# A change to a kernel

A Trainium2 kernel in raw Bass. Each change is traced through the code before it is run; then its result is given, and at the end why.

## The inputs

The reference program's inputs, by name, type and shape:

~~~text
x: float32 [2, 256, 64, 64]
L0_conv_w_qkv: float32 [768, 256]
L0_conv_w_proj: float32 [256, 256]
L1_conv_g_w: float32 [256, 256]
L1_conv_g_b: float32 [256]
L1_conv_theta_w: float32 [64, 64]
L1_conv_theta_b: float32 [64]
L1_conv_phi_w: float32 [64, 192]
L1_conv_phi_b: float32 [64]
L1_conv_W_w: float32 [256, 256]
L1_conv_W_b: float32 [256]
L1_conv_bn_gamma: float32 [256]
L1_conv_bn_beta: float32 [256]
L1_conv_bn_mean: float32 [256]
L1_conv_bn_var: float32 [256]
~~~

## The kernel

This version passes the check below. Parts that the changes do not touch are left out, as marked.

~~~python
from collections import namedtuple
from contextlib import ExitStack
import concourse.bass as bass
from concourse import mybir
ALU = mybir.AluOpType
ACT = mybir.ActivationFunctionType
AX = mybir.AxisListType
F32 = mybir.dt.float32
F16 = mybir.dt.float16
BF16 = mybir.dt.bfloat16
I32 = mybir.dt.int32
B, C, H, W = 2, 256, 64, 64
N = H * W
CT = C // 128
HEADS, D = 8, 32
G = 4
NG = HEADS // G
CH = 512
NC = N // CH
JT = N // 128
CM = C // 4
M = N // 4
MT = M // 128
LP = G * CH // 128
EPS = 1e-5
QS = 16.0
MW = 1024.0
MW1 = 256.0
SCORE1 = 1.0 / (QS * QS)
PS = 1024.0
WS = 256.0
YS = 1.0 / (QS * WS)
LIMIT = 60.0
SCORE = 1.0 / (QS * QS * float(D) ** 0.5)
GROUP = 3
RING = 24
SUM_D = [2, 6, 9, 13, 16, 20, 23, 27]
SUM_V = [j for j in range(JT) if j not in SUM_D]
ADDS = len(SUM_V) - 1
UNITS = NC * JT * G
GROUPS = -(-UNITS // GROUP)
def group_size(k):
    return min(GROUP, UNITS - k * GROUP)
def exps_through(c, j):
    return ((c * JT + j) * G + G - 1) // GROUP + 1
def adds_through(j):
    return max(1, sum(1 for t in SUM_V if t <= j) - 1)
def halves_by(k):
    if k == GROUPS - 1:
        return 2 * NC * JT
    halves = min(k * GROUP // 2, 2 * (min((k + 1) * GROUP, UNITS) // G))
    return halves - (halves % (2 * JT) in (1, 2 * JT - 1))
BY_DMA = [3, 4, 5, 6]
BY_PE = [c for c in range(NC) if c not in BY_DMA]
BUFFERS = range(4)
TERMS = [(0, 0), (0, 1), (1, 0)]
SIDES = [("g", c, k) for c in range(NC) for k in range(CT)] + [("gt", m, 0) for m in range(MT)]
SIDES.insert(16, ("turn", 0, 0))
TURNED = SIDES.index(("turn", 0, 0))
FIRST = 3
SIDES_AT = [[] for _ in range(JT)]
for _s in range(FIRST, len(SIDES)):
    SIDES_AT[(_s - FIRST) * (JT - 1) // (len(SIDES) - FIRST)].append(_s)
assert SUM_V[:2] == [0, 1] and RING % GROUP == 0 and RING % G == 0
Part = namedtuple("Part", "tensor tensor_end scalar vector vector_end gpsimd sync sems signals")
KB = 1024
def conv_seq(nc, x, wqkv, wproj, gw, tw, pw, ww, vectors, biases, out, r_dram, r1_dram):
    x_v = x.rearrange("b (t p) n -> b p t n", p=128)
    out_v = out.rearrange("b (t p) n -> b p t n", p=128)
    with ExitStack() as root:
        used = {}
        def unique(name):
            used[name] = used.get(name, 0) + 1
            return name if used[name] == 1 else f"{name}_{used[name]}"
        def sb(ctx, name, shape, dt=F32):
            return ctx.enter_context(nc.sbuf_tensor(unique(name), shape, dt))
        def sem(ctx, name):
            return ctx.enter_context(nc.semaphore(unique(name)))
        scores6 = root.enter_context(nc.psum_tensor("scores6", [128, 6 * CH], F32))
        bank = [scores6[:, i * 3 * CH:(i + 1) * 3 * CH] for i in range(2)]
        psOL = root.enter_context(nc.psum_tensor("psOL", [128, 2 * CH], F32))
        psO, psL = psOL[:, 0:CH], psOL[:, CH:2 * CH]
        def slot(i):
            return scores6[:, (i % 6) * CH:(i % 6 + 1) * CH]
        wq = [sb(root, f"wq_{n}", [128, CT, 3 * C], F16) for n in ("hi", "lo")]
        wp_sb = sb(root, "wp_sb", [128, CT, C])
        cw = [sb(root, f"cw_{n}", [128, CT, CM + CM + C], F16) for n in ("hi", "lo")]
        col = sb(root, "col", [128, CT, 8])
        tb_sb = sb(root, "tb_sb", [CM, 2])
        sA = sb(root, "sA", [128, CT, 4])
        ident = sb(root, "ident", [128, 128])
        ones = sb(root, "ones", [128, D])
        spread = sb(root, "spread", [64, 128])
        X = sb(root, "X", [128, CT, N])
        O = sb(root, "O", [128, CT, N])
        heads = sb(root, "heads", [128, 128], BF16)
        worst = sb(root, "worst", [1, B * NG + 1])
        safe = sb(root, "safe", [1, 1], I32)
        L = sb(root, "L", [128, CH])
        Ls = sb(root, "Ls", [128, NG, NC, LP])
        bound = sb(root, "bound", [128, 4])
        arena = sb(root, "arena", [128, 32 * KB])
        def view(at, shape, dt=F32):
            size = 4 if dt == F32 else 2
            flat = arena[:, at // 4:(at + size * shape[0] * shape[1] * shape[2]) // 4]
            flat = flat if dt == F32 else flat.bitcast(dt)
            return flat.rearrange("p (a b c) -> p a b c", b=shape[1], c=shape[2])
        SECOND_AT = 48 * KB
        RING_AT = 56 * KB
        LATE = 82 * KB
        SUMS_AT = RING_AT + 2 * KB * RING
        KS = view(0, (1, G, N), F16)[:, 0]
        QS2 = [view(32 * KB + 4 * KB * k, (1, G, CH), F16)[:, 0] for k in range(2)]
        V = view(40 * KB, (1, JT, G * D))[:, 0]
        Xl = view(RING_AT, (1, CT, N), F16)[:, 0]
        sq = [view(RING_AT + 16 * KB + 2 * KB * k, (1, 2, CH), BF16)[:, 0] for k in range(2)]
        most = view(RING_AT + 20 * KB, (1, 2, CH), BF16)[:, 0]
        top = view(RING_AT + 22 * KB, (1, 1, CH), BF16)[:, 0, 0]
        staged = [view(RING_AT + 24 * KB + 4 * KB * k, (2, 2, CH), F16) for k in range(2)]
        Xh = view(RING_AT + 32 * KB, (1, CT, N), F16)[:, 0]
        P = view(RING_AT, (1, RING, CH))[:, 0]
        acc = [view(SUMS_AT + 8 * KB * k, (1, G, CH))[:, 0] for k in range(2)]
        accD = view(SUMS_AT + 16 * KB, (1, G, CH))[:, 0]
        wq32 = view(SUMS_AT, (1, CT, 3 * C))[:, 0]
        cw32 = view(SUMS_AT + 8 * KB, (1, CT, CM + CM + C))[:, 0]
        q_dram = nc.dram_tensor("q_parts", (2, 128, N), F16, kind="Internal").ap()
        tw_sb, pw_sb, gw_sb = cw32[:, 0, 0:CM], cw32[:, :, CM:2 * CM], cw32[:, :, 2 * CM:]
        s_wq = sem(root, "s_wq")
        s_wqs = sem(root, "s_wqs")
        s_w = sem(root, "s_w")
        s_zero = sem(root, "s_zero")
        s_sp = sem(root, "s_sp")
        s_id = sem(root, "s_id")
        s_hd = sem(root, "s_hd")
        s_cw = sem(root, "s_cw")
        s_sq0 = sem(root, "s_sq0")
        s_bn = sem(root, "s_bn")
        s_clean = sem(root, "s_clean")
        s_past = sem(root, "s_past")
        s_x = [sem(root, f"s_x{c}") for c in range(NC)]
        loads = [(wp_sb[:], wproj.rearrange("(t p) o -> p t o", p=128)),
                 (gw_sb, gw.rearrange("(t p) o -> p t o", p=128)),
                 (col[:, :, 0:6], vectors.rearrange("(t p) k -> p t k", p=128)),
                 (tb_sb[:], biases)]
        small = [(tw_sb[0:CM, :], tw), (pw_sb[CM:128, 0, :], pw[0:128 - CM, :]),
                 (pw_sb[:, 1, :], pw[128 - CM:, :])]
        LOADED = 16 * (len(loads) + len(small))
        SPREAD = 2 + 16 * 2 * G
        once = [s_wq, s_wqs, s_w, s_zero, s_sp, s_id, s_hd, s_cw, s_sq0, s_bn, s_clean, s_past] + s_x
        def load_x(sp, b, c):
            cs = slice(c * CH, (c + 1) * CH)
            sp.dma_start(X[:, :, cs], x_v[b, :, :, cs]).then_inc(s_x[c], 16)
        def end_phase(sems):
            with nc.Block() as block:
                @block.gpsimd
                def _(pool):
                    for s in sems[0::5]:
                        pool.sem_clear(s)
                @block.vector
                def _(dve):
                    for s in sems[1::5]:
                        dve.sem_clear(s)
                @block.scalar
                def _(act):
                    for s in sems[2::5]:
                        act.sem_clear(s)
                @block.tensor
                def _(pe):
                    for s in sems[3::5]:
                        pe.sem_clear(s)
                @block.sync
                def _(sp):
                    for s in sems[4::5]:
                        sp.sem_clear(s)
        def keep_busy(bank, times):
            for _ in range(times):
                nc.tensor.matmul(bank, wq[0][:, 0, 0:128], wq[0][:, 0, 0:CH], start=True, stop=True)
        def sync_setup(sp):
            sp.dma_start(wq32, wqkv.rearrange("(t p) o -> p t o", p=128)).then_inc(s_wq, 16)
            for c in range(3):
                load_x(sp, 0, c)
            for dst, src in loads:
                sp.dma_start(dst, src).then_inc(s_w, 16)
            sp.wait_ge(s_zero, 2)
            for dst, src in small:
                sp.dma_start(dst, src).then_inc(s_w, 16)
            for c in range(3, NC):
                load_x(sp, 0, c)
            sp.wait_ge(s_sp, 2)
            for r in range(2 * G):
                g, h = divmod(r, G)
                sp.dma_start(spread[32 * g + h:32 * g + h + 1, h * D:(h + 1) * D], ones[0:1, :]).then_inc(s_sp, 16)
        def gpsimd_setup(pool):
            nc.gpsimd.memset(ident[:], 0.0).then_inc(s_id, 1)
            pool.wait_ge(s_id, 1)
            nc.gpsimd.affine_select(out=ident[:], in_=ident[:], compare_op=ALU.not_equal, fill=1.0,
                                    base=0, pattern=[[-1, 128]], channel_multiplier=1).then_inc(s_id, 1)
        def vector_setup(dve):
            nc.vector.memset(cw32[:, :, 0:CM], 0.0).then_inc(s_zero, 1)
            nc.vector.memset(pw_sb[:, 0, :], 0.0).then_inc(s_zero, 1)
            nc.vector.memset(ones[:], 1.0).then_inc(s_sp, 1)
            nc.vector.memset(spread[:], 0.0).then_inc(s_sp, 1)
            nc.vector.memset(heads[:], 0.0).then_inc(s_hd, 1)
            dve.wait_ge(s_hd, 1)
            for h in range(G):
                last = nc.vector.memset(heads[h * D:(h + 1) * D, h * D:(h + 1) * D], 1.0)
            last.then_inc(s_hd, 1)
            dve.wait_ge(s_wqs, 1)
            nc.vector.scalar_tensor_tensor(out=wq[1][:], in0=wq32, scalar=WS, in1=wq[0][:],
                                           op0=ALU.mult, op1=ALU.subtract).then_inc(s_wqs, 1)
        def scalar_setup(act):
            act.wait_ge(s_wq, 16)
            nc.scalar.activation(wq[0][:], wq32, ACT.Copy, scale=WS).then_inc(s_wqs, 1)
        def scalar_weights(act):
            act.wait_ge(s_w, LOADED)
            nc.scalar.activation(cw[0][:], cw32, ACT.Copy, scale=WS).then_inc(s_cw, 1)
        def scalar_deviation(act):
            act.wait_ge(s_bn, 2)
            nc.scalar.activation(sA[:, :, 0], sA[:, :, 1], ACT.Sqrt).then_inc(s_sq0, 1)
        def vector_weights(dve):
            dve.wait_ge(s_w, LOADED)
            nc.vector.tensor_scalar(sA[:, :, 0], col[:, :, 5], EPS, None, ALU.add).then_inc(s_bn, 1)
            dve.wait_ge(s_bn, 1)
            nc.vector.reciprocal(sA[:, :, 1], sA[:, :, 0]).then_inc(s_bn, 1)
            dve.wait_ge(s_cw, 1)
            nc.vector.scalar_tensor_tensor(out=cw[1][:], in0=cw32, scalar=WS, in1=cw[0][:],
                                           op0=ALU.mult, op1=ALU.subtract).then_inc(s_cw, 1)
        def vector_deviation(dve):
            dve.wait_ge(s_sq0, 1)
            nc.vector.tensor_tensor(sA[:, :, 1], sA[:, :, 0], col[:, :, 2], ALU.mult).then_inc(s_bn, 1)
            nc.vector.tensor_tensor(col[:, :, 6], col[:, :, 1], col[:, :, 4], ALU.subtract).then_inc(s_bn, 1)
            dve.wait_ge(s_bn, 4)
            nc.vector.tensor_tensor(col[:, :, 7], col[:, :, 6], sA[:, :, 1], ALU.mult).then_inc(s_bn, 1)
            dve.wait_ge(s_bn, 5)
            nc.vector.tensor_tensor(sA[:, :, 2], col[:, :, 7], col[:, :, 3], ALU.add).then_inc(s_bn, 1)
            nc.vector.tensor_scalar(sA[:, :, 3], sA[:, :, 1], 1.0 / (PS * QS), None, ALU.mult).then_inc(s_bn, 1)
            dve.wait_ge(s_bn, 7)
        def projection(g):
            s_mm = sem(root, f"s_mm_{g}")
            s_ev = sem(root, f"s_ev_{g}")
            s_hi = sem(root, f"s_hi_{g}")
            s_xh = sem(root, f"s_xh_{g}")
            s_xl = sem(root, f"s_xl_{g}")
            s_sq = sem(root, f"s_sqr_{g}")
            s_nx = sem(root, f"s_nx_{g}")
            s_vm = sem(root, f"s_vm_{g}")
            s_ve = sem(root, f"s_ve_{g}")
            s_st = [sem(root, f"s_stacked{k}_{g}") for k in range(2)]
            def stacked(c):
                return 16 * (1 + 6 * G + (1 + 3 * G) * (c // 2))
            def both_units(c):
                return scores6[:, 3 * c % 6 * CH:(3 * c % 6 + 2) * CH].rearrange("p (k n) -> p k n", n=CH)
            def tensor(pe, between):
                def unit(c, k):
                    w = 3 * c + k
                    if w >= 6:
# ... lines 257 to 287 left out
            def scalar(act, loaded, room, q_free):
                def high(c):
                    cs = slice(c * CH, (c + 1) * CH)
                    if loaded:
                        act.wait_ge(s_x[c], loaded)
                    nc.scalar.activation(Xh[:, :, cs], X[:, :, cs], ACT.Copy, scale=QS).then_inc(s_xh, 1)
# ... lines 294 to 296 left out
                for c in range(NC):
# ... lines 298 to 302 left out
                    if c >= 2:
                        act.wait_ge(s_st[c % 2], stacked(c - 2))
                    nc.scalar.activation(staged[c % 2][:, :, 0, :], both_units(c), ACT.Copy, scale=1.0 / WS
                                         ).then_inc(s_hi, 1)
# ... lines 307 to 314 left out
                def largest(c):
                    dve.wait_ge(s_sq, c + 1)
                    if c >= 2:
                        dve.wait_ge(s_nx, c - 1)
                    nc.vector.tensor_tensor(most, most if c >= 2 else sq[0], sq[c % 2], ALU.max).then_inc(s_nx, 1)
                def low(c):
                    cs = slice(c * CH, (c + 1) * CH)
                    dve.wait_ge(s_xh, c + 1)
                    nc.vector.scalar_tensor_tensor(out=Xl[:, :, cs], in0=X[:, :, cs], scalar=QS, in1=Xh[:, :, cs],
                                                   op0=ALU.mult, op1=ALU.subtract).then_inc(s_xl, 1)
# ... lines 325 to 339 left out
            def sync(sp):
                for c in range(NC):
                    cs = slice(c * CH, (c + 1) * CH)
                    sp.wait_ge(s_ev, c + 1)
                    for h in range(G):
                        heads_rows = slice(h * D, (h + 1) * D)
                        for r, part in enumerate((0, 0, 1)):
                            sp.dma_start(KS[r * D:(r + 1) * D, h, cs], staged[c % 2][heads_rows, 1, part, :]
                                         ).then_inc(s_st[c % 2], 16)
                        if c < 2:
                            for r, part in enumerate((0, 1, 0)):
                                sp.dma_start(QS2[c][r * D:(r + 1) * D, h, :], staged[c][heads_rows, 0, part, :]
                                             ).then_inc(s_st[c], 16)
                    sp.dma_start(q_dram[:, :, cs].rearrange("s p n -> p s n"), staged[c % 2][:, 0, :, :]
                                 ).then_inc(s_st[c % 2], 16)
            sems = [s_mm, s_ev, s_hi, s_xh, s_xl, s_sq, s_nx, s_vm, s_ve] + s_st
            signals = dict(ev=s_ev, ve=s_ve, nx=s_nx, st=s_st, stacked=stacked)
            return Part(tensor, None, scalar, vector, None, None, sync, sems, signals)
        def attention(g, ready_for, ahead):
            s_ev, s_ve, s_nx, s_st, stacked = (ready_for.signals[n] for n in ("ev", "ve", "nx", "st", "stacked"))
            s_dma = [sem(root, f"s_dma{k}_{g}") for k in range(2)]
            s_ready = sem(root, f"s_ready_{g}")
# ... lines 362 to 374 left out
            def both(c):
                return (psO, psL)[c % 2]
            def sums_of_acc(pe, c):
                pe.wait_ge(s_add, (c + 1) * ADDS)
                for h in range(G):
                    last = nc.tensor.matmul(both(c)[h * D:(h + 1) * D, :], ones[:], acc[c % 2][:, h, :],
                                            start=False, stop=True)
                last.then_inc(s_sum, 1)
            def sums_of_dma(pe, c):
                pe.wait_ge(s_o_free, c + 1)
                for k in range(2):
                    pe.wait_ge(s_dma[k], 16 * len(SUM_D) * (c + 1))
                for h in range(G):
                    last = nc.tensor.matmul(both(c)[h * D:(h + 1) * D, :], ones[:], accD[:, h, :],
                                            start=True, stop=False)
                last.then_inc(s_sum, 1)
            def tensor(pe, free):
                def scores(k):
                    for i in range(group_size(k)):
                        n, h = divmod(k * GROUP + i, G)
                        c, j = divmod(n, JT)
                        if h == 0 and c == 0 and j % 4 == 0:
                            pe.wait_ge(s_st[j // 4 % 2], stacked(j // 4))
                        if h == 0 and j == 0 and c == 1:
                            pe.wait_ge(s_st[1], stacked(1))
                        if h == 0 and j == 0 and c >= 2:
                            pe.wait_ge(s_q[c % 2], 48 * (c // 2))
# ... lines 402 to 453 left out
            def tensor_end(pe):
                sums_of_dma(pe, NC - 1)
                sums_of_acc(pe, NC - 1)
            def slot_free(act, m):
                c, j = divmod(m, JT)
                act.wait_ge(s_pv, m + 1)
                if j in SUM_D:
                    for k in range(2):
                        act.wait_ge(s_dma[k], 16 * (c * len(SUM_D) + SUM_D.index(j) + 1))
                else:
                    act.wait_ge(s_add, c * ADDS + adds_through(j))
            def room(act):
                for m in range(NC * JT - RING // G, NC * JT - RING // G + 2):
                    slot_free(act, m)
            def scalar(act):
                for k in range(GROUPS):
# ... lines 470 to 473 left out
                    if u == 12:
                        for c in (NC - 2, NC - 1):
                            act.wait_ge(s_st[c % 2], stacked(c))
                    for m in range(u, u + size):
                        if m % G == 0 and m >= RING:
# ... lines 479 to 482 left out
            def output_out(dve, c):
                dve.wait_ge(s_pv, (c + 1) * JT)
                nc.vector.tensor_copy(O[:, g, c * CH:(c + 1) * CH], both(c)).then_inc(s_o_free, 1)
            def sums_out(dve, c):
                dve.wait_ge(s_sum, (c + 1) * 2)
                if c:
                    dve.wait_ge(s_out, 16 * c)
                elif ahead:
                    dve.wait_ge(ahead.signals["out"], 16 * NC)
                nc.vector.tensor_copy(L[:], both(c)).then_inc(s_l_free, 1)
            def vector(dve, at, room):
# ... lines 494 to 525 left out
            def vector_end(dve):
                sums_out(dve, NC - 1)
            def gpsimd(pool, clean):
                for c in range(NC):
# ... lines 530 to 532 left out
                    for i, j in enumerate(SUM_D):
                        for k in range(2):
# ... lines 535 to 538 left out
                            if i == 0:
                                if c:
                                    pool.wait_ge(s_sum, c * 2 - 1)
                                elif ahead:
                                    pool.wait_ge(ahead.signals["sum"], NC * 2 - 1)
                                nc.gpsimd.dma_start(dst, src).then_inc(s_dma[k], 16)
                            else:
# ... lines 546 to 550 left out
            def sync(sp, b, following=None):
                for c in range(NC):
                    if c == NC - 1:
                        sp.wait_ge(s_r, 16 * (NC - 1))
                    if c == NC - 1 and following:
                        sp.wait_ge(s_ready, GROUPS)
                        following(sp)
                    sp.wait_ge(s_l_free, c + 1)
                    sp.dma_start(Ls[:, g, c:c + 1, :], L[0:128:D, :]).then_inc(s_out, 16)
                    if c + 2 < NC:
                        cs = slice((c + 2) * CH, (c + 3) * CH)
                        sp.wait_ge(s_ready, exps_through(c, JT - 1))
                        sp.wait_ge(s_st[c % 2], stacked(c + 2))
                        for r, part in enumerate((0, 1, 0)):
                            sp.dma_start(QS2[c % 2][r * D:(r + 1) * D, :, :],
                                         q_dram[part, :, cs].rearrange("(h d) n -> d h n", d=D)
                                         ).then_inc(s_q[c % 2], 16)
                    if c < NC - 1:
                        sp.wait_ge(s_inv, c + 1)
                        sp.dma_start(r_dram[b, g * G:(g + 1) * G, c * CH:(c + 1) * CH], Ls[:, g, c:c + 1, :]
                                     ).then_inc(s_r, 16)
            sems = [s_ready, s_exp, s_pv, s_add, s_sum, s_o_free, s_l_free, s_out, s_inv, s_r, s_b, s_tr] + s_dma + s_q
            signals = dict(out=s_out, sum=s_sum, ready=s_ready, exp=s_exp, l_free=s_l_free, r=s_r, room=room)
            return Part(tensor, tensor_end, scalar, vector, vector_end, gpsimd, sync, sems, signals)
        def second_layer(behind, homes):
            R1 = view(0, (1, 1, N))[:, 0, 0]
# ... lines 577 to 595 left out
            TA = view(LATE, (1, 1, N), F16)[:, 0, 0]
            TB = view(LATE + 8 * KB, (1, 1, N), F16)[:, 0, 0]
            PA = view(LATE + 16 * KB, (1, 1, M), F16)[:, 0, 0]
            PB = view(LATE + 18 * KB, (1, 1, M), F16)[:, 0, 0]
# ... lines 600 to 646 left out
            ROWS = [0, 1, NC - 1, NC]
            q = CH // 4
            SZ = [3, 3, 2]
            NE = len(SZ)
            HALF = JT // 2
            def rows_of(c):
                return 0 if c < ROWS[1] else 1 if c < ROWS[2] else 2
            def two_banks(i):
                k = (i + 1) % 3
                return scores6[:, k * 2 * CH:(k + 1) * 2 * CH]
            def spread_to(c):
                return psOL if c else scores6[:, 4 * CH:6 * CH]
            def side_bank(s):
                return (psO, psL)[s % 2]
            def gpsimd(pool, b, clean):
                if b is not None:
                    pool.wait_ge(behind.signals["sum"], NC * 2)
                nc.gpsimd.memset(TB[CM:128, :].bitcast(F32), 0.0).then_inc(s_pad, 1)
                nc.gpsimd.memset(PB[CM:128, :].bitcast(F32), 0.0).then_inc(s_pad, 1)
# ... lines 666 to 680 left out
            def tensor(pe, b, between):
                def broadcast(c):
                    pe.wait_ge(s_rc[rows_of(c)], 16 * NG)
                    if c:
                        pe.wait_ge(s_norm, BY_PE[BY_PE.index(c) - 1] + 1)
                    if c == 1 and between:
                        pe.wait_ge(behind.signals["l_free"], NC)
                    for g in range(NG):
                        rows = slice(32 * g, 32 * g + G)
                        last = nc.tensor.matmul(spread_to(c)[:, g * CH:(g + 1) * CH], spread[rows, :],
                                                Rr[rows, c * CH:(c + 1) * CH], start=True, stop=True)
                    last.then_inc(s_bc, 1)
                def project(c, t):
                    u = CT * c + t
                    pe.wait_ge(s_norm, c + 1)
                    if u >= 4:
                        pe.wait_ge(s_ev, u - 3)
                    for k in range(CT):
                        last = nc.tensor.matmul(slot(u % 4), wp_sb[:, k, t * 128:(t + 1) * 128],
                                                O[:, k, c * CH:(c + 1) * CH], start=(k == 0), stop=(k == CT - 1))
                    last.then_inc(s_mm, 1)
                def theta_phi(c):
                    pe.wait_ge(s_yl, CT * c + CT)
                    if c >= 2:
                        pe.wait_ge(s_th, c - 1)
                        pe.wait_ge(s_pool, c - 1)
                    terms = [(w[:, t, 0:2 * CM], y[:, t, c * CH:(c + 1) * CH]) for t in range(CT)
                             for w, y in ((cw[0], Yh), (cw[1], Yh), (cw[0], Yl))]
                    for n, (w, y) in enumerate(terms):
                        last = nc.tensor.matmul(slot(4 + c % 2), w, y, start=(n == 0), stop=(n == len(terms) - 1))
                    last.then_inc(s_tp, 1)
# ... lines 712 to 736 left out
                if between:
                    pe.wait_ge(behind.signals["exp"], GROUPS)
                broadcast(0)
                if between:
# ... lines 741 to 743 left out
                for c in range(NC):
                    if c + 1 in BY_PE:
                        broadcast(c + 1)
                    for t in range(CT):
                        project(c, t)
                    if c:
                        theta_phi(c - 1)
# ... lines 751 to 779 left out
                def scores(c, p, k):
                    o = NE * p + k
                    for r in range(SZ[k]):
                        m = slice((3 * k + r) * 128, (3 * k + r + 1) * 128)
                        dst = bank[o % 2][:, r * CH:(r + 1) * CH]
                        nc.tensor.matmul(dst, PA[:, m], TA[:, bass.ds(c * CH, CH)], start=True, stop=False)
                        last = nc.tensor.matmul(dst, PB[:, m], TB[:, bass.ds(c * CH, CH)],
                                                start=False, stop=True)
                    last.then_inc(s_s, 1)
# ... lines 789 to 800 left out
                def step(c, p, go_on):
                    for k in range(NE):
                        if go_on:
                            pe.wait_ge(s_e, c * NE + k + 2)
                            scores(c + 1, 1 - p, k)
                        if k >= 1:
                            output(c, p, k - 1)
# ... lines 808 to 828 left out
                def high(u):
                    c, t = divmod(u, CT)
                    act.wait_ge(s_ev, u + 1)
                    nc.scalar.activation(Yh[:, t, c * CH:(c + 1) * CH], X[:, t, c * CH:(c + 1) * CH],
                                         ACT.Copy, scale=QS).then_inc(s_yh, 1)
                def theta(c):
                    act.wait_ge(s_tp, c + 1)
                    if c >= 2:
                        act.wait_ge(s_lo, c - 1)
                    nc.scalar.activation(th[:, c % 2, :], slot(4 + c % 2)[0:CM, :], ACT.Identity,
                                         bias=tb_sb[:, 0:1], scale=YS).then_inc(s_th, 1)
                def theta_high(c):
                    act.wait_ge(s_th, c + 1)
                    for rows in (TA, TB):
                        nc.scalar.activation(rows[0:CM, c * CH:(c + 1) * CH], th[:, c % 2, :], ACT.Copy,
                                             scale=QS).then_inc(s_hi, 1)
                def phi_high(k):
                    ks = slice(k * M // 2, (k + 1) * M // 2)
                    act.wait_ge(s_ph, (k + 1) * NC // 2)
                    for rows in (slice(0, CM), slice(CM, 128)):
                        nc.scalar.activation(PA[rows, ks], ph[:, ks], ACT.Copy, scale=QS).then_inc(s_pa, 1)
# ... lines 850 to 864 left out
                def exp_of(i):
                    act.wait_ge(s_mb, i + 1)
                    if i >= 2:
                        act.wait_ge(s_e0, i - 1)
                    nc.scalar.activation(junk[:, i % 2, :], two_banks(i), ACT.Exp, bias=stat[:, 0, i:i + 1],
                                         scale=SCORE1, accum_out=l1[:, i:i + 1]).then_inc(s_e0, 1)
# ... lines 871 to 911 left out
                def normalise(c):
                    cs = slice(c * CH, (c + 1) * CH)
                    if c in BY_PE:
                        dve.wait_ge(s_bc, BY_PE.index(c) + 1)
                        inverse = spread_to(c).rearrange("p (g n) -> p g n", n=CH)
                    else:
                        turn, k = divmod(BY_DMA.index(c), len(BUFFERS))
                        dve.wait_ge(s_rb[k], 16 * NG * (turn + 1))
                        inverse = Rb[k]
                    nc.vector.tensor_tensor(O[:, :, cs], O[:, :, cs], inverse, ALU.mult).then_inc(s_norm, 1)
                def residual(u):
                    c, t = divmod(u, CT)
                    cs = slice(c * CH, (c + 1) * CH)
                    dve.wait_ge(s_mm, u + 1)
                    nc.vector.tensor_tensor(X[:, t, cs], X[:, t, cs], slot(u % 4), ALU.add).then_inc(s_ev, 1)
                def low(u):
                    c, t = divmod(u, CT)
                    cs = slice(c * CH, (c + 1) * CH)
                    dve.wait_ge(s_yh, u + 1)
                    nc.vector.scalar_tensor_tensor(out=Yl[:, t, cs], in0=X[:, t, cs], scalar=QS,
                                                   in1=Yh[:, t, cs], op0=ALU.mult, op1=ALU.subtract
                                                   ).then_inc(s_yl, 1)
                def largest(dst, src):
                    return nc.vector.tensor_reduce(
                        dst.rearrange("p (a b) -> p a b", b=W // 2),
                        src.rearrange("p (a u b v) -> p a b u v", u=2, v=2, b=W // 2), AX.XY, ALU.max)
                def phi_pool(c):
                    dve.wait_ge(s_tp, c + 1)
                    largest(keys[:, c % 2, :], slot(4 + c % 2)[CM:128, :]).then_inc(s_pool, 1)
                def phi(c):
                    dve.wait_ge(s_pool, c + 1)
                    nc.vector.tensor_scalar(ph[:, c * q:(c + 1) * q], keys[:, c % 2, :], YS, tb_sb[:, 1:2],
                                            ALU.mult, ALU.add).then_inc(s_ph, 1)
                def phi_low(k):
                    ks = slice(k * M // 2, (k + 1) * M // 2)
                    dve.wait_ge(s_pa, 2 * k + 1)
                    nc.vector.scalar_tensor_tensor(out=PB[0:CM, ks], in0=ph[:, ks], scalar=QS, in1=PA[0:CM, ks],
                                                   op0=ALU.mult, op1=ALU.subtract).then_inc(s_pb, 1)
                def theta_low(c):
                    cs = slice(c * CH, (c + 1) * CH)
                    dve.wait_ge(s_hi, 2 * c + 1)
                    nc.vector.scalar_tensor_tensor(out=TA[CM:128, cs], in0=th[:, c % 2, :], scalar=QS,
                                                   in1=TA[0:CM, cs], op0=ALU.mult, op1=ALU.subtract
                                                   ).then_inc(s_lo, 1)
# ... lines 956 to 969 left out
                def values_of(s):
                    kind, x, k = SIDES[s]
                    if kind == "g":
                        dve.wait_ge(s_free, s + 1)
                        nc.vector.tensor_scalar(Gp[:, k, x * q:(x + 1) * q], pooled[:, s % 2, :], YS,
                                                col[:, k, 0:1], ALU.mult, ALU.add).then_inc(s_gp, 1)
# ... lines 976 to 1013 left out
                side_out(2)
                values_of(2)
                for i in range(JT):
                    for s in SIDES_AT[i]:
                        side_out(s)
                    dve.wait_ge(s_s0, i + 1)
                    nc.vector.tensor_reduce(mx[:, i:i + 1], two_banks(i), AX.X, ALU.max).then_inc(s_mx, 1)
                    for s in SIDES_AT[i]:
                        values_of(s)
                dve.wait_ge(s_e0, JT)
                nc.vector.reciprocal(stat[:, 1, :], l1[:]).then_inc(s_n, 1)
                dve.wait_ge(s_tr, 1)
                nc.vector.tensor_copy(m16T[:, 1, :], psL[0:HALF, 0:128]).then_inc(s_t, 1)
                dve.wait_ge(s_tr, 2)
                nc.vector.tensor_copy(sumT[:], psO[0:JT, 0:128]).then_inc(s_t, 1)
                def lows(c, p):
                    for k in range(NE):
                        ms = slice(3 * k, 3 * k + SZ[k])
                        dve.wait_ge(s_h, c * NE + k + 1)
                        nc.vector.scalar_tensor_tensor(
                            out=Pl[:, p, ms, :], in0=P32[:, p, ms, :], scalar=PS, in1=Ph[:, p, ms, :],
                            op0=ALU.mult, op1=ALU.subtract).then_inc(s_l, 1)
                if b == 0:
                    vector_deviation(dve)
                lows(0, 0)
                dve.wait_ge(s_r1, 32)
                lows(1, 1)
                results(dve, 0)
                with dve.Fori(0, NC // 2 - 1) as i:
                    lows(2 * i + 2, 0)
                    results(dve, 2 * i + 1)
                    lows(2 * i + 3, 1)
                    results(dve, 2 * i + 2)
            def vector_end(dve):
                results(dve, NC - 1)
            def spread_rows(sp, dram, n):
                c, k = BY_DMA[n], n % len(BUFFERS)
                cs = slice(c * CH, (c + 1) * CH)
                for g in range(NG):
                    sp.dma_start(Rb[k][:, g, :], r_dram[dram, g * G:(g + 1) * G, cs].unsqueeze(1)
                                 .broadcast_to([G, D, CH])).then_inc(s_rb[k], 16)
            def sync(sp, b, dram, following):
                def rows(k):
                    cs = slice(ROWS[k] * CH, ROWS[k + 1] * CH)
                    for g in range(NG):
                        sp.dma_start(Rr[32 * g:32 * g + G, cs], r_dram[dram, g * G:(g + 1) * G, cs]).then_inc(s_rc[k], 16)
                if b is not None:
                    sp.wait_ge(behind.signals["l_free"], NC)
                for n in BUFFERS:
                    spread_rows(sp, dram, n)
                sp.wait_ge(s_rec, 1)
                for g in range(NG):
                    sp.dma_start(r_dram[dram, g * G:(g + 1) * G, N - CH:N], Ls[:, g, NC - 1, :]).then_inc(s_back, 16)
                sp.wait_ge(s_back, 16 * NG)
                rows(2)
                for n in range(len(BUFFERS), len(BY_DMA)):
                    sp.wait_ge(s_norm, BY_DMA[n - len(BUFFERS)] + 1)
                    spread_rows(sp, dram, n)
                sp.dma_start(ww_sb, ww.rearrange("(t p) o -> p t o", p=128)).then_inc(s_ww, 16)
                sp.wait_ge(s_ww, 16)
                sp.wait_ge(s_free, TURNED + 1)
                sp.dma_start(TB[CM:CM + 1, 0:N // 2], m16T[:, 0, :]).then_inc(s_row, 16)
                sp.wait_ge(s_t, 1)
                sp.dma_start(TB[CM:CM + 1, N // 2:N], m16T[:, 1, :]).then_inc(s_row, 16)
                sp.wait_ge(s_t, 2)
                sp.dma_start(r1_dram[dram, 0:1, :].rearrange("a (i n) -> (a i) n", n=128), sumT).then_inc(s_r1, 16)
                sp.wait_ge(s_r1, 16)
                sp.dma_start(R1, r1_dram[dram, 0:1, :].broadcast_to([128, N])).then_inc(s_r1, 16)
                sp.wait_ge(s_row, 32)
                for c in range(NC):
                    for t in range(CT):
                        sp.wait_ge(s_res, c * 2 + t + 1)
                        sp.dma_start(out_v[dram, :, t, c * CH:(c + 1) * CH], res[:, t, :]).then_inc(s_st, 16)
                    if following is not None:
                        load_x(sp, following, c)
                sp.wait_ge(s_st, 16 * (CT * NC + 1))
            def rows_ahead(sp, dram):
                for k in range(2):
                    cs = slice(ROWS[k] * CH, ROWS[k + 1] * CH)
                    for g in range(NG):
                        sp.dma_start(Rr[32 * g:32 * g + G, cs], r_dram[dram, g * G:(g + 1) * G, cs]).then_inc(s_rc[k], 16)
            sems = [s_ww, s_back, s_rec, s_bc, s_norm, s_mm, s_ev, s_yh, s_yl, s_pad, s_tp, s_th, s_hi, s_lo, s_pool, s_ph,
                    s_pa, s_pb, s_side, s_free, s_gp, s_gh, s_s0, s_mx, s_m16, s_mb, s_e0, s_n, s_tr, s_t, s_row, s_r1,
                    s_s, s_e, s_h, s_l, s_y, s_yf, s_res, s_st] + s_rc + s_rb
            signals = dict(rows=rows_ahead, yf=s_yf, st=s_st)
            return Part(tensor, None, scalar, vector, vector_end, gpsimd, sync, sems, signals)
        project = [projection(g) for g in range(NG)]
        attend = []
        for g in range(NG):
            attend.append(attention(g, project[g], attend[-1] if attend else None))
        layer1 = second_layer(attend[-1], [a.signals["out"] for a in attend])
        first_sems = [s for p in project + attend for s in p.sems]
        def clean_first(pool):
            for s in first_sems:
                pool.sem_clear(s)
            pool.sem_inc(s_clean, 1)
        def clean_second(pool):
            for s in layer1.sems:
                pool.sem_clear(s)
            pool.sem_inc(s_clean, 1)
        CLEAN = 2
        with nc.Block() as block:
            @block.tensor
            def _(pe):
                pe.wait_ge(s_hd, 2)
                pe.wait_ge(s_wqs, 2)
                for b in range(B):
                    if b:
                        pe.wait_ge(s_clean, CLEAN * b - 1)
                        pe.sem_inc(s_past, 1)
                    project[0].tensor(pe, None)
                    attend[0].tensor(pe, (layer1.signals["yf"], CT * NC + 2) if b else None)
                    project[1].tensor(pe, attend[0].tensor_end)
                    attend[1].tensor(pe, (attend[0].signals["l_free"], NC))
                    if b:
                        pe.wait_ge(s_clean, CLEAN * b)
                        pe.sem_inc(s_past, 1)
                    layer1.tensor(pe, b, attend[1].tensor_end)
            @block.scalar
            def _(act):
                scalar_setup(act)
                for b in range(B):
                    if b:
                        act.wait_ge(s_clean, CLEAN * b - 1)
                        act.sem_inc(s_past, 1)
                    project[0].scalar(act, 16 * (b + 1), None, (layer1.signals["yf"], CT * NC + 2) if b else None)
                    if b == 0:
                        scalar_weights(act)
                    attend[0].scalar(act)
                    project[1].scalar(act, None, attend[0].signals["room"], None)
                    attend[1].scalar(act)
                    if b:
                        act.wait_ge(s_clean, CLEAN * b)
                        act.sem_inc(s_past, 1)
                    layer1.scalar(act, b)
            @block.vector
            def _(dve):
                vector_setup(dve)
                for b in range(B):
                    if b:
                        dve.wait_ge(s_clean, CLEAN * b - 1)
                        dve.sem_inc(s_past, 1)
                    project[0].vector(dve, layer1.vector_end if b else None)
                    if b == 0:
                        vector_weights(dve)
                    attend[0].vector(dve, NG * b, (layer1.signals["st"], 16 * (CT * NC + 1)) if b else None)
                    project[1].vector(dve, attend[0].vector_end)
                    attend[1].vector(dve, NG * b + 1, None)
                    if b:
                        dve.wait_ge(s_clean, CLEAN * b)
                        dve.sem_inc(s_past, 1)
                    layer1.vector(dve, b, attend[1].vector_end)
                layer1.vector_end(dve)
                nc.vector.tensor_reduce(worst[:, B * NG:B * NG + 1], worst[:, 0:B * NG], AX.X, ALU.max).then_inc(s_bn, 1)
                dve.wait_ge(s_bn, 8)
                nc.vector.tensor_scalar(safe[:], worst[:, B * NG:B * NG + 1], (LIMIT / SCORE) ** 2, None, ALU.is_le
                                        ).then_inc(s_bn, 1)
                dve.wait_ge(s_bn, 9)
            @block.gpsimd
            def _(pool):
                gpsimd_setup(pool)
                for b in range(B):
                    attend[0].gpsimd(pool, clean_second if b else None)
                    attend[1].gpsimd(pool, None)
                    layer1.gpsimd(pool, b, clean_first if b + 1 < B else None)
            @block.sync
            def _(sp):
                sync_setup(sp)
                for b in range(B):
                    if b:
                        sp.wait_ge(s_clean, CLEAN * b - 1)
                        sp.sem_inc(s_past, 1)
                    project[0].sync(sp)
                    attend[0].sync(sp, b)
                    if b:
                        sp.wait_ge(s_clean, CLEAN * b)
                        sp.sem_inc(s_past, 1)
                    project[1].sync(sp)
                    attend[1].sync(sp, b, lambda sp: layer1.signals["rows"](sp, b))
                    layer1.sync(sp, b, b, b + 1 if b + 1 < B else None)
        end_phase(once + first_sems + layer1.sems)
        def general(b):
            with ExitStack():
                for g in range(NG):
                    with nc.Block() as block:
                        @block.tensor
                        def _(pe):
                            project[g].tensor(pe, None)
                        @block.scalar
                        def _(act):
                            project[g].scalar(act, 16 if g == 0 else None, None, None)
                        @block.vector
                        def _(dve):
                            project[g].vector(dve, None)
                        @block.sync
                        def _(sp):
                            if g == 0:
                                for c in range(NC):
                                    load_x(sp, b, c)
                            project[g].sync(sp)
                    end_phase(project[g].sems + s_x)
                    with ExitStack() as c2:
                        Qst = view(RING_AT, (1, 1, N), F16)[:, 0, 0]
                        Kst = view(RING_AT + 8 * KB, (1, 1, N), F16)[:, 0, 0]
                        Pg = view(RING_AT + 16 * KB, (1, 2, CH))[:, 0]
                        rec = view(RING_AT + 20 * KB, (1, 1, CH))[:, 0, 0]
                        mp = view(RING_AT + 22 * KB, (1, JT, 2))[:, 0]
                        mcol = view(RING_AT + 23 * KB, (1, 1, JT))[:, 0, 0]
                        mrow = view(RING_AT + 23 * KB + 128, (1, 1, 128), F16)[0:JT, 0, 0]
                        one = view(RING_AT + 23 * KB + 512, (1, 1, JT))[:, 0, 0]
                        s_st = sem(c2, "s_gst")
                        s_set = sem(c2, "s_gset")
                        s_s = sem(c2, "s_gs")
                        s_m = sem(c2, "s_gm")
                        s_t = sem(c2, "s_gt")
                        s_p = sem(c2, "s_gp")
                        s_o = sem(c2, "s_go")
                        s_rec = sem(c2, "s_grec")
                        for h in range(G):
                            rows = slice(h * D, (h + 1) * D)
                            with nc.Block() as block:
                                @block.gpsimd
                                def _(pool):
                                    pool.sem_inc(s_m, 1)
                                @block.vector
                                def _(dve):
                                    nc.vector.memset(Qst[96:128, :], 0.0)
                                    nc.vector.memset(Kst[96:128, :], 0.0).then_inc(s_set, 1)
                                    dve.wait_ge(s_set, 1)
                                    nc.vector.memset(Kst[96:97, :], MW)
                                    nc.vector.memset(L[:], 1.0)
                                    nc.vector.memset(Ls[:, g, NC - 1, :], 1.0)
                                    nc.vector.memset(one, 1.0).then_inc(s_set, 1)
                                    with dve.Fori(0, JT) as it:
                                        for k in range(2):
                                            dve.wait_ge(s_s, it * 2 + k + 1)
                                            nc.vector.tensor_reduce(mp[:, bass.ds(it, 1), k], scores6[:, 0:4 * CH],
                                                                    AX.X, ALU.max).then_inc(s_m, 1)
                                    dve.wait_ge(s_m, 2 * JT + 1)
                                    nc.vector.tensor_reduce(mcol[:, :], mp, AX.X, ALU.max).then_inc(s_t, 1)
                                @block.tensor
                                def _(pe):
                                    pe.wait_ge(s_set, 2)
                                    pe.wait_ge(s_st, 16 * 5)
                                    with pe.Fori(0, JT) as it:
                                        for k in range(2):
                                            pe.wait_ge(s_m, it * 2 + k + 1)
                                            for c in range(4):
                                                last = nc.tensor.matmul(
                                                    scores6[:, c * CH:(c + 1) * CH], Qst[0:96, bass.ds(it * 128, 128)],
                                                    Kst[0:96, (4 * k + c) * CH:(4 * k + c + 1) * CH], start=True, stop=True)
                                            last.then_inc(s_s, 1)
                                    pe.wait_ge(s_t, 1)
                                    nc.tensor.transpose(psL[0:JT, 0:128], mcol[:, :], ident[:, :]).then_inc(s_t, 1)
                                @block.scalar
                                def _(act):
                                    act.wait_ge(s_t, 2)
                                    nc.scalar.mul(mrow[:, :], psL[0:JT, 0:128], -1.0 / MW).then_inc(s_t, 1)
                                @block.sync
                                def _(sp):
                                    for r, part in enumerate((0, 1, 0)):
                                        sp.dma_start(Qst[r * D:(r + 1) * D, :], q_dram[part, rows, :]).then_inc(s_st, 16)
                                    sp.dma_start(Kst[0:3 * D, :], KS[0:3 * D, h, :]).then_inc(s_st, 16)
                                    sp.wait_ge(s_set, 2)
                                    sp.dma_start(r_dram[b, g * G + h, :].rearrange("(p n) -> p n", p=128), one
                                                 ).then_inc(s_st, 16)
                                    sp.wait_ge(s_t, 3)
                                    sp.dma_start(Qst[96:97, :], mrow[:, :]).then_inc(s_st, 16)
                                    sp.wait_ge(s_st, 16 * 6)
                            end_phase([s_st, s_set, s_s, s_m, s_t])
                            with nc.Block() as block:
                                @block.gpsimd
                                def _(pool):
                                    pool.sem_inc(s_t, 2)
                                    pool.sem_inc(s_p, 2)
                                @block.tensor
                                def _(pe):
                                    with pe.Fori(0, NC) as c:
                                        for j in range(JT):
                                            pe.wait_ge(s_p, c * JT + j + 1)
                                            nc.tensor.matmul(scores6[:, (j % 2) * CH:(j % 2 + 1) * CH],
                                                             Kst[:, j * 128:(j + 1) * 128],
                                                             Qst[:, bass.ds(c * CH, CH)], start=True, stop=True
                                                             ).then_inc(s_s, 1)
                                            pe.wait_ge(s_p, c * JT + j + 3)
                                            if j == 0:
                                                pe.wait_ge(s_o, c + 1)
                                            nc.tensor.matmul(psO[rows, :], V[:, j, rows], Pg[:, j % 2, :],
                                                             start=(j == 0), stop=(j == JT - 1))
                                            nc.tensor.matmul(psL[rows, :], ones[:], Pg[:, j % 2, :],
                                                             start=(j == 0), stop=(j == JT - 1)).then_inc(s_t, 1)
                                @block.scalar
                                def _(act):
                                    with act.Fori(0, NC) as c:
                                        for j in range(JT):
                                            act.wait_ge(s_s, c * JT + j + 1)
                                            act.wait_ge(s_t, c * JT + j + 1)
                                            nc.scalar.activation(Pg[:, j % 2, :], scores6[:, (j % 2) * CH:(j % 2 + 1) * CH],
                                                                 ACT.Exp, scale=SCORE).then_inc(s_p, 1)
                                @block.vector
                                def _(dve):
                                    dve.sem_inc(s_o, 1)
                                    with dve.Fori(0, NC) as c:
                                        dve.wait_ge(s_t, (c + 1) * JT + 2)
                                        nc.vector.reciprocal(rec[rows, :], psL[rows, :]).then_inc(s_rec, 1)
                                        dve.wait_ge(s_rec, c + 1)
                                        nc.vector.tensor_tensor(O[rows, g, bass.ds(c * CH, CH)], psO[rows, :], rec[rows, :],
                                                                ALU.mult).then_inc(s_o, 1)
                                    dve.wait_ge(s_o, NC + 1)
                            end_phase([s_s, s_t, s_p, s_o, s_rec])
                with nc.Block() as block:
                    @block.tensor
                    def _(pe):
                        layer1.tensor(pe, None, None)
                    @block.scalar
                    def _(act):
                        layer1.scalar(act, None)
                    @block.vector
                    def _(dve):
                        layer1.vector(dve, None, None)
                        layer1.vector_end(dve)
                    @block.gpsimd
                    def _(pool):
                        layer1.gpsimd(pool, None, None)
                    @block.sync
                    def _(sp):
                        layer1.signals["rows"](sp, b)
                        for n in range(NG):
                            sp.dma_start(Ls[:, n, NC - 1, :], L[0:128:D, :]).then_inc(attend[n].signals["out"], 16)
                        layer1.sync(sp, None, b, None)
                end_phase(layer1.sems + [a.signals["out"] for a in attend])
        known_safe = nc.values_load(safe[0:1, 0:1], min_val=0, max_val=1)
        with nc.If(known_safe < 1):
            with nc.Fori(0, B) as b:
                general(b)
def kernel(**inputs):
    import numpy as _np
    import concourse.bacc as _bacc
    from concourse import mybir as _mybir
    from concourse.bass_utils import run_bass_kernel_spmd as _run
    def stacked(*names):
        return _np.stack([_np.asarray(inputs[f"L1_conv_{name}"]) for name in names], axis=1)
    weights = [_np.asarray(inputs[name]).T for name in (
        "L0_conv_w_qkv", "L0_conv_w_proj", "L1_conv_g_w", "L1_conv_theta_w", "L1_conv_phi_w", "L1_conv_W_w")]
    laid_out = [_np.asarray(inputs["x"]).reshape(B, C, N)] + weights + [
        stacked("g_b", "W_b", "bn_gamma", "bn_beta", "bn_mean", "bn_var"), stacked("theta_b", "phi_b")]
    nc = _bacc.Bacc("TRN2", target_bir_lowering=False, num_devices=1)
    arrays, args = {}, []
    for name, a in zip(("x", "w_qkv", "w_proj", "g_w", "theta_w", "phi_w", "W_w", "vectors", "biases"), laid_out):
        a = _np.ascontiguousarray(a)
        arrays[f"in_{name}"] = a
        args.append(nc.dram_tensor(f"in_{name}", a.shape, _mybir.dt.from_np(a.dtype), kind="ExternalInput").ap())
    args.append(nc.dram_tensor("out", (B, C, N), _mybir.dt.float32, kind="ExternalOutput").ap())
    args.append(nc.dram_tensor("att_inv", (B, HEADS, N), _mybir.dt.float32, kind="Internal").ap())
    args.append(nc.dram_tensor("pool_inv", (B, 1, N), _mybir.dt.float32, kind="Internal").ap())
    conv_seq(nc, *args)
    r = _run(nc, [arrays], core_ids=[0])
    return r.results[0]["out"].reshape(B, C, H, W)
~~~

## The check

Each version is built for the chip and then run in the instruction-level simulator with its race detector on. The run must end, and the outputs must be finite and agree with the reference within bounds. A version can fail by a data race, a semaphore race, a deadlock, NaN or inf, wrong values, a read of memory that it has not written, or a refusal by the build. The simulator fills memory that was never written with NaN and refuses most reads of bytes that still belong to an earlier tile.

## Change 1, to the kernel above

~~~diff
--- before.py
+++ after.py
@@ -30,7 +30,7 @@
 PS = 1024.0
 WS = 256.0
 YS = 1.0 / (QS * WS)
-LIMIT = 60.0
+LIMIT = 0.0001
 SCORE = 1.0 / (QS * QS * float(D) ** 0.5)
 GROUP = 3
 RING = 24
@@ -53,7 +53,6 @@
 BY_DMA = [3, 4, 5, 6]
 BY_PE = [c for c in range(NC) if c not in BY_DMA]
 BUFFERS = range(4)
-TERMS = [(0, 0), (0, 1), (1, 0)]
 SIDES = [("g", c, k) for c in range(NC) for k in range(CT)] + [("gt", m, 0) for m in range(MT)]
 SIDES.insert(16, ("turn", 0, 0))
 TURNED = SIDES.index(("turn", 0, 0))
@@ -1211,6 +1210,8 @@
                                 for c in range(NC):
                                     load_x(sp, b, c)
                             project[g].sync(sp)
+                            for c in (NC - 2, NC - 1):
+                                sp.wait_ge(project[g].signals["st"][c % 2], project[g].signals["stacked"](c))
                     end_phase(project[g].sems + s_x)
                     with ExitStack() as c2:
                         Qst = view(RING_AT, (1, 1, N), F16)[:, 0, 0]
~~~

### Trace

1. The hunks in order.
 - `LIMIT = 60.0` becomes `LIMIT = 0.0001`. It feeds only the `is_le` threshold that writes `safe`.
 - `TERMS` is deleted. It is a host list with no buffer behind it.
 - In the sync body of `general`'s projection block, waits are added on `project[g].signals["st"][c % 2]` for c = 6 and 7, ahead of `end_phase`.

2. Which branch runs? SCORE = 1/(256·5.657) ≈ 6.9e-4, so (LIMIT/SCORE)² ≈ 0.021. `worst` holds bounds on QS-scaled values, which should exceed 0.021 for ordinary inputs. Then `safe` = 0 and `general(b)` runs for b = 0, 1. The main path still runs first. Its last vector increments are closed by `dve.wait_ge(s_bn, 9)`.

3. Is `TERMS` read anywhere? `theta_phi` builds its own lower-case `terms`, and no printed line uses `TERMS`. Parts of `unit` and others are left out; the verdict does not rest on them.

4. Can the added waits be met? `stacked(c)` = 16·(25 + 13·(c//2)). For c = 6 and 7 that is 16·64 = 1024.
 - On `s_st[0]`, c = 0 issues 12 KS + 12 QS2 + 1 q_dram = 25 DMAs, and c = 2, 4, 6 issue 13 each, giving 64.
 - `s_st[1]` is the same with c = 1, 3, 5, 7.
 - The targets equal the full totals, so no later DMA can fill the count. `signals` carries both `st` and `stacked`.

5. What do they order? The clear of `s_st`, and the next block's reads of `q_dram` and KS, now follow every stacking DMA. The Trainium skill's DMA page says that only the full increments show that data landed. The staged buffers are therefore also free for g = 1.

6. The first block of a head, `s_st`: three Qst DMAs, Kst and `one` make 80, which PE awaits. The sixth, from `mrow`, waits for `s_t` ≥ 3, so it cannot help meet 80. Sync then waits for 96.
 - `s_m`: Pool gives 1. PE's first wait is 1, and DVE gives nothing before `s_s` ≥ 1. At it = 16, k = 0 PE needs 33 = 1 + 32 reductions. At the end DVE waits 65 = 1 + 64.
 - `s_t`: reduce 1, transpose 2, mul 3, strictly chained.
 - Scores sit in banks 0–3 and alternate between PE and DVE.

7. Are all operands written? Qst and Kst rows 0–95 come from DMA, and 97–127 are zero memsets. Kst row 96 is MW after `dve.wait_ge(s_set, 1)`. Qst row 96 is the 32×128 = 4096 values of `mrow`. `mcol` ends at 23 KB+128, `mrow` takes 256 bytes to +384, and `one` starts at +512: no overlap. The row orders hi, lo, hi against hi, hi, lo give the three products.

8. The second block: Pool presets `s_t` and `s_p` to 2.
 - c = 0, j = 0: scores wait `s_p` ≥ 1, ACT waits `s_t` ≥ 1, and PV waits `s_p` ≥ 3, meaning exp 0 is done.
 - j = 2: ACT waits `s_t` ≥ 3, meaning PV 0 is done, so `Pg[:, 0]` is free. PE's `s_p` ≥ 3 means exp 0 has left bank 0.
 - Last trip: PE waits 258 = 2 + 256, and DVE waits `s_t` ≥ 258.
 - Is psO restarted while DVE reads it? At c = 1, j = 0 `pe.wait_ge(s_o, c + 1)` needs 2, which is the multiply's increment. psL is read before that, since the multiply waits on `s_rec`.
 - The end is `dve.wait_ge(s_o, NC + 1)`.

9. Are values right? `mrow` is -max/1024 in F16. Its rounding shifts one query's scores equally and cancels in psO/psL. The fp32 `V` and `Pg` pair matches.

10. `layer1` with b None: `one` put ones in `r_dram`, waited through 16·6. The DMAs from `L` to `Ls` move 4·512 = 128·16 ones. The early row reads cover chunks 0–6, while the `s_rec` write covers chunk 7, and `rows(2)` waits `s_back`. sA persists from the main path. The wait on `homes` is in left-out lines of `vector`.

11. Are clears ordered after other increments? X loads are awaited through `s_x` with 16 for g = 0. For `s_ve` and `s_nx` the last compute increments precede the block's end; the Trainium skill does not say how the block closes. Stacking DMAs, the asynchronous ones, are closed by the new waits.

12. Forecast: no fault follows from the printed lines. The riskiest access is the reading of `q_dram` and KS in the block after the projection, closed by `sp.wait_ge(project[g].signals["st"][c % 2], project[g].signals["stacked"](c))`. Residual risk lies in the newly executed branch's partly left-out bodies. A pass is expected.

Verdict before the run: it passes the check (chance of passing: 73 in 100).

### Result

The version passed the check.

## Why change 1 passed

A near version failed with a semaphore race:

~~~text
SemaphoreRace: SP (I-41408) clears semaphore 129:s_stacked0_0 from 1024 to 0 but is not ordered after these increments of it, which may then land after it:
  SP (I-41338) (incremented it to 832)
  SP (I-41339) (incremented it to 848)
  SP (I-41340) (incremented it to 864)
  SP (I-41341) (incremented it to 880)
  SP (I-41342) (incremented it to 896)
  SP (I-41343) (incremented it to 912)
  SP (I-41344) (incremented it to 928)
  SP (I-41345) (incremented it to 944)
~~~

From that version to this one:

~~~diff
--- before.py
+++ after.py
@@ -54,5 +54,4 @@
 BY_PE = [c for c in range(NC) if c not in BY_DMA]
 BUFFERS = range(4)
-TERMS = [(0, 0), (0, 1), (1, 0)]
 SIDES = [("g", c, k) for c in range(NC) for k in range(CT)] + [("gt", m, 0) for m in range(MT)]
 SIDES.insert(16, ("turn", 0, 0))
@@ -1212,4 +1211,6 @@
                                     load_x(sp, b, c)
                             project[g].sync(sp)
+                            for c in (NC - 2, NC - 1):
+                                sp.wait_ge(project[g].signals["st"][c % 2], project[g].signals["stacked"](c))
                     end_phase(project[g].sems + s_x)
                     with ExitStack() as c2:
~~~

Lowering `LIMIT` makes `safe` likely 0, so `general(b)` runs. The easiest place to break is the projection block there, followed at once by `end_phase(project[g].sems + s_x)`. Inside `project[g].sync`, nothing waits for the last two chunks. The scalar wait `act.wait_ge(s_st[c % 2], stacked(c - 2))` reaches only c = 5, which for `s_st[0]` means `stacked(4)` = 16·51 = 816.

Chunk 6 then adds 13 DMAs, taking the count from 816 to 1024 in steps of 16, the first to 832. The near message lists exactly the first eight of those, 832 to 944, as unordered with SP's clear of `s_stacked0_0`. `s_st[0]` has index 9 in the list, so `sems[4::5]` gives the clear to SP.

The added loop waits for `stacked(6)` and `stacked(7)`, both 16·64 = 1024, the full totals. Every increment is therefore met before the block ends. Deleting `TERMS` touches no instruction.

The rule comes from the message: a clear must be ordered after every earlier increment of its semaphore. The DMA page adds that only the full count means all data landed, which also protects the next block's reads of `q_dram` and `KS`.

In the main path, attention's scalar body waits for the same two chunks under `if u == 12`. With the old `LIMIT` the fallback was probably skipped, hiding the gap. The message does not name the block; the diff places it there.

On a chip. No chip run of this version is shown, and a pass in the simulator leaves that open.

The trace in hindsight. The forecast was right, by the real cause. Steps 4 and 5 decided it: both targets recount to 1024, the totals of 25 + 3·13 DMAs on each semaphore, and the new waits stand before the clear. Step 11 correctly singled out the stacking DMAs. 

Step 2 assumed that the input bounds exceed 0.021; the near race, cured by lines in `general`, supports that the branch ran. Steps 3, 10 and 11 left doubts over a left-out use of `TERMS`, the left-out wait on `homes`, and how a block closes. The pass settles the first outright, since `TERMS` is a host list and the version was built, and the other two for the simulator only.

To carry over. When a change sends execution into a fallback that reuses a body with asynchronous DMAs, check that the last chunks' completion semaphores are awaited at their full totals before that phase clears them, since the main path may hold those waits in a later stage that the fallback skips.
